# Perceiver layer with cross-attention, a state-space block and mixture of experts

A Trainium2 kernel in raw Bass, and a series of changes to it. Each change is traced through the code, then its result is given.

The kernel normalises 1024 tokens, runs cross-attention over 16 batches of 1601 context rows, then a state-space block and a routed expert block. Every phase is a block in which each engine has its own instruction stream, and counting semaphores order the streams. In attention each batch is cut into 13 tiles: the tensor engine makes key chunks, values, scores and output products, the vector engine takes maxima and subtracts them, the scalar engine applies Exp, and the GPSIMD engine folds row sums and scales values. The keys of batch n + 1 are made during batch n through the two ps_k banks, each chunk being read by the scalar engine (high part) and then the vector engine (low part). The expert phase gathers weights for 27 row tiles into three rotating buffers while the matmuls of earlier tiles run.

## The inputs

The reference program's inputs, by name, type and shape:

~~~text
x: float32 [16, 64, 256]
ctx_1024: float32 [16, 1601, 256]
L0_xattn_Wq: float32 [256, 256]
L0_xattn_bq: float32 [256]
L0_xattn_Wk: float32 [256, 256]
L0_xattn_bk: float32 [256]
L0_xattn_Wv: float32 [256, 256]
L0_xattn_bv: float32 [256]
L0_xattn_Wo: float32 [256, 256]
L0_xattn_bo: float32 [256]
L0_attn_W_in: float32 [1160, 256]
L0_attn_W_conv: float32 [512, 1, 4]
L0_attn_b_conv: float32 [512]
L0_attn_A_log: float32 [8, 64, 64]
L0_attn_D: float32 [8, 64]
L0_attn_dt_bias: float32 [8]
L0_attn_norm_w: float32 [512]
L0_attn_W_out: float32 [256, 512]
L0_ffn_Ws1: float32 [256, 1024]
L0_ffn_bs1: float32 [1024]
L0_ffn_Ws2: float32 [512, 256]
L0_ffn_bs2: float32 [256]
L0_ffn_We1: float32 [12, 256, 1536]
L0_ffn_be1: float32 [12, 1536]
L0_ffn_We2: float32 [12, 768, 256]
L0_ffn_be2: float32 [12, 256]
L0_ffn_Wr: float32 [256, 12]
L0_ffn_br: float32 [12]
~~~

## The kernel

This version passes the check below. Parts that the changes do not touch are left out, as marked.

~~~python
from contextlib import ExitStack
import numpy as np
import concourse.bass as bass
from concourse import mybir
F32 = mybir.dt.float32
F32R = mybir.dt.float32r
BF16 = mybir.dt.bfloat16
U32 = mybir.dt.uint32
ALU = mybir.AluOpType
ACT = mybir.ActivationFunctionType
AX_X = mybir.AxisListType.X
P = 128
NB, L, D = 16, 64, 256
TOK = NB * L
TT = TOK // P
KD = D // P
LN_EPS = 1e-5
S = 1601
H, DH = 16, 16
ROWS = [P] * (S // P) + [S % P]
NT = len(ROWS)
HC = P // DH
HQ = 4
KCH = [(0, 401), (401, 400), (801, 400), (1201, 400)]
NK = KD * len(KCH)
SLOTS = 5
SLOT = [k for _ in range(4) for k in range(4)] + [k for _ in range(2) for k in range(5)]
SUM_LAG = 2
LAG = 3
DI, NS, NH, HD = 512, 64, 8, 64
XC = DI // P
UNITS = P // 2
RMS_EPS = 1e-6
FAR = 2.0 ** 100
A_MIN = 1e-25
E, HR, HS = 12, 768, 512
TAU = 1.5
RTILES = (2 * TOK + E * (P - 1)) // P
BUFS = 3
# ... lines 40 to 48 left out
    def link(self, ins):
        self.did(ins)
        self.wait()
def load_inputs(nc, d, sb):
    with ExitStack() as ctx:
        loaded = ctx.enter_context(nc.semaphore("l_loaded"))
        made = ctx.enter_context(nc.semaphore("l_made"))
        chain = ctx.enter_context(nc.semaphore("l_chain"))
        block = ctx.enter_context(nc.Block())
        @block.sync
        def _(sp):
            sp.dma_start(sb["x"][:, :, :], d["x"].rearrange("(t p) d -> p t d", p=P)).then_inc(loaded, 16)
            sp.wait_ge(loaded, 16)
        @block.gpsimd
        def _(pool):
            c = Chain(pool, made)
            c.link(pool.memset(sb["ident"][:, :], 0.0))
            c.link(pool.memset(sb["hmask"][:, :], 1.0))
            c.link(pool.memset(sb["minus_half"][:, :], -0.5))
            c.link(pool.memset(sb["zeros"][:, :], 0.0))
            c.link(pool.affine_select(out=sb["ident"][:, :], in_=sb["ident"][:, :], compare_op=ALU.not_equal,
                                     fill=1.0, base=0, pattern=[[-1, P]], channel_multiplier=1))
            c.link(pool.affine_select(out=sb["hmask"][:, :], in_=sb["hmask"][:, :], compare_op=ALU.is_ge,
                                      fill=0.0, base=0, pattern=[[-DH, HC]], channel_multiplier=1))
            c.link(pool.affine_select(out=sb["hmask"][:, :], in_=sb["hmask"][:, :], compare_op=ALU.is_ge,
                                      fill=0.0, base=DH - 1, pattern=[[DH, HC]], channel_multiplier=-1))
        @block.vector
        def _(dve):
            dve.wait_ge(made, 7)
            for i in range(HQ):
                for c in range(KD):
                    ins = nc.vector.tensor_reduce(sb["qmask"][:, c * HQ + i:c * HQ + i + 1], sb["hmask"][:, i::HQ],
                                                  AX_X, ALU.add)
            ins.then_inc(chain, 1)
def layer_norm(nc, sb, tag, xln=None):
    with ExitStack() as ctx:
        stats = ctx.enter_context(nc.sbuf_tensor(f"{tag}_stats", [P, TT, 6], F32))
        mv = ctx.enter_context(nc.sbuf_tensor(f"{tag}_mv", [P, TT, 2], F32))
        vare = ctx.enter_context(nc.sbuf_tensor(f"{tag}_vare", [P, TT], F32))
        rstd = ctx.enter_context(nc.sbuf_tensor(f"{tag}_rstd", [P, TT], F32))
        if xln is None:
            xln = ctx.enter_context(nc.sbuf_tensor(f"{tag}_xln", [P, TT, D], F32))
        ps = ctx.enter_context(nc.psum_tensor(f"{tag}_ps", [P, 4, 512], F32))
        chain = ctx.enter_context(nc.semaphore(f"{tag}_chain"))
        var_ready = ctx.enter_context(nc.semaphore(f"{tag}_var_ready"))
        rstd_ready = ctx.enter_context(nc.semaphore(f"{tag}_rstd_ready"))
        xln_ready = ctx.enter_context(nc.semaphore(f"{tag}_xln_ready"))
        turned = ctx.enter_context(nc.semaphore(f"{tag}_turned"))
        copied = ctx.enter_context(nc.semaphore(f"{tag}_copied"))
        block = ctx.enter_context(nc.Block())
        @block.vector
        def _(dve):
            c = Chain(dve, chain)
            for t in range(TT):
                c.did(nc.vector.bn_stats(stats[:, t, :], sb["x"][:, t, :]))
            c.wait()
            for t in range(TT):
                c.did(nc.vector.bn_aggr(mv[:, t, :], stats[:, t, :]))
            c.wait()
            nc.vector.tensor_scalar(vare[:, :], mv[:, :, 1], LN_EPS, None, ALU.add).then_inc(var_ready, 1)
            dve.wait_ge(rstd_ready, 1)
            for t in range(TT):
                nc.vector.tensor_scalar(xln[:, t, :], sb["x"][:, t, :], mv[:, t, 0:1], rstd[:, t:t + 1],
                                        ALU.subtract, ALU.mult).then_inc(xln_ready, 1)
        @block.gpsimd
        def _(pool):
            pool.wait_ge(var_ready, 1)
            pool.tensor_tensor(rstd[:, :], vare[:, :], sb["minus_half"][:, :], ALU.pow).then_inc(rstd_ready, 1)
        @block.tensor
        def _(pe):
            for t in range(TT):
                pe.wait_ge(xln_ready, t + 1)
                if t >= 4:
                    pe.wait_ge(copied, t - 3)
                for c in range(KD):
                    ins = nc.tensor.transpose(ps[:, t % 4, c * P:(c + 1) * P], xln[:, t, c * P:(c + 1) * P],
                                              sb["ident"][:, :])
                ins.then_inc(turned, 1)
        @block.scalar
        def _(act):
            for t in range(TT):
                act.wait_ge(turned, t + 1)
                nc.scalar.copy(sb["xlnT"][:, :, t * P:(t + 1) * P],
                               ps[:, t % 4, 0:KD * P].rearrange("p (c s) -> p c s", c=KD)).then_inc(copied, 1)
# ... lines 133 to 144 left out
SSM_LOADS = 14
# ... lines 146 to 161 left out
def query_projection(nc, d, sb, a, m, ssm_loaded, slots_cleared):
    with ExitStack() as ctx:
        wq = ctx.enter_context(nc.sbuf_tensor("wq", [P, KD, D], F32))
        bq = ctx.enter_context(nc.sbuf_tensor("bq", [P, KD], F32))
        q = ctx.enter_context(nc.sbuf_tensor("q", [P, KD, TOK], F32))
        bqs = ctx.enter_context(nc.sbuf_tensor("bqs", [P, KD], F32))
        ps = ctx.enter_context(nc.psum_tensor("q_ps", [P, 4, 512], F32))
        loaded = ctx.enter_context(nc.semaphore("q_loaded"))
        rest = ctx.enter_context(nc.semaphore("q_rest"))
        scaled = ctx.enter_context(nc.semaphore("q_scaled"))
        done = ctx.enter_context(nc.semaphore("q_done"))
        high = ctx.enter_context(nc.semaphore("q_high"))
        made = ctx.enter_context(nc.semaphore("q_made"))
        block = ctx.enter_context(nc.Block())
        @block.gpsimd
        def _(pool):
            build_selectors(pool, m, made)
        @block.sync
        def _(sp):
            sp.dma_start(wq[:, :, :], d["wq"].rearrange("(c p) n -> p c n", p=P)).then_inc(loaded, 16)
            sp.dma_start(bq[:, :], d["bq"]).then_inc(loaded, 16)
            for name, t in (("wk", a["wk"]), ("wv", a["wv"]), ("wo", a["wo"])):
                sp.dma_start(t[:, :, :], d[name].rearrange("(c p) n -> p c n", p=P)).then_inc(rest, 16)
            sp.dma_start(a["bk"][:, :], d["bk"]).then_inc(rest, 16)
            sp.dma_start(a["bv"][:, :], d["bv"].partition_broadcast(P)).then_inc(rest, 16)
            sp.dma_start(a["bo"][:, :], d["bo"].partition_broadcast(P)).then_inc(rest, 16)
            load_ssm(sp, d, m, ssm_loaded)
            sp.dma_start(d["x_slots"].rearrange("(t p) d -> p t d", p=P),
                         sb["zeros"][:, :].unsqueeze(1).broadcast_to([P, RTILES, D])).then_inc(slots_cleared, 16)
            sp.wait_ge(rest, 96)
        @block.tensor
        def _(pe):
            pe.wait_ge(loaded, 32)
            for m in range(KD):
                for n in range(2):
                    for k in range(KD):
                        ins = nc.tensor.matmul(ps[:, 2 * m + n, :], wq[:, k, m * P:(m + 1) * P],
                                               sb["xlnT"][:, k, n * 512:(n + 1) * 512],
                                               start=(k == 0), stop=(k == KD - 1))
                    ins.then_inc(done, 1)
        @block.scalar
        def _(act):
            act.wait_ge(loaded, 32)
            nc.scalar.mul(bqs[:, :], bq[:, :], DH ** -0.5).then_inc(scaled, 1)
            act.wait_ge(scaled, 1)
            for j in range(2 * KD):
                m, n = j // 2, j % 2
                act.wait_ge(done, j + 1)
                nc.scalar.activation(q[:, m, n * 512:(n + 1) * 512], ps[:, j, :], ACT.Identity,
                                     bias=bqs[:, m:m + 1], scale=DH ** -0.5).then_inc(scaled, 1)
                act.wait_ge(scaled, j + 2)
                nc.scalar.copy(a["qTh"][:, m, n * 512:(n + 1) * 512], q[:, m, n * 512:(n + 1) * 512])\
                    .then_inc(high, 1)
        @block.vector
        def _(dve):
            for j in range(2 * KD):
                m, n = j // 2, j % 2
                dve.wait_ge(high, j + 1)
                part = a["qTh"][:, m, n * 512:(n + 1) * 512].bitcast(F32)
                nc.vector.tensor_tensor(a["qTl"][:, m, n * 512:(n + 1) * 512], q[:, m, n * 512:(n + 1) * 512],
                                        part, ALU.subtract)
def attention(nc, d, sb, a):
    with ExitStack() as ctx:
        def sbuf(name, shape, dt=F32):
            return ctx.enter_context(nc.sbuf_tensor(name, shape, dt))
        def sem(name):
            return ctx.enter_context(nc.semaphore(name))
# ... lines 229 to 231 left out
        prob = sbuf("prob", [P, SLOTS, H, L])
        mx = sbuf("mx", [P, SLOTS, H])
        vb = sbuf("vb", [P, SLOTS, D])
        half = sbuf("half", [P, 2, H, L // 2])
        z = sbuf("z", [P, 2, H])
        rz = sbuf("rz", [P, 2, H])
        vn = sbuf("vn", [P, SLOTS, D])
        otmp = sbuf("otmp", [P, KD, HQ, L])
        ps_s = [ctx.enter_context(nc.psum_tensor(f"ps_s{i}", [P, 2, 512], F32)) for i in range(2)]
        ps_v = ctx.enter_context(nc.psum_tensor("ps_v", [P, 512], F32))
        ps_k = [ctx.enter_context(nc.psum_tensor(f"ps_k{i}", [P, 512], F32)) for i in range(2)]
        ps_o = ctx.enter_context(nc.psum_tensor("ps_o", [P, 512], F32))
        ctx_loaded = [sem("ctx_loaded0"), sem("ctx_loaded1")]
        qbd_ready = sem("qbd_ready")
        k_product = sem("k_product")
        kh_ready = sem("kh_ready")
# ... lines 248 to 252 left out
        sub_ready = sem("sub_ready")
        exp_ready = sem("exp_ready")
        half_ready = sem("half_ready")
        z_ready = sem("z_ready")
        rz_ready = sem("rz_ready")
        vn_ready = sem("vn_ready")
        pv_done = sem("pv_done")
        o_ready = sem("o_ready")
        o_half = sem("o_half")
        o_read = sem("o_read")
        block = ctx.enter_context(nc.Block())
        def pairs(eng, batch, tail=None):
            for par in range(2):
                batch(par, par)
            with eng.Fori(1, NB // 2 - 1) as it:
                for par in range(2):
                    batch(it * 2 + par, par)
            for par in range(2):
                batch(NB - 2 + par, par)
            if tail:
                tail()
        def is_first(n):
            return isinstance(n, int) and n == 0
        def is_last(n):
            return isinstance(n, int) and n == NB - 1
        def before(t, par, back):
            i = (NT * par + t - back) % (2 * NT)
            return ROWS[i % NT], SLOT[i], i % 2
        @block.sync
        def _(sp):
            def batch(n, par):
                if not (isinstance(n, int) and n < 2):
                    sp.wait_ge(v_product, (n - 1) * NT)
                sp.dma_start(ctxT[par][:, :, :], d["ctxT"][n].rearrange("(c p) s -> p c s", p=P))\
                  .then_inc(ctx_loaded[par], 16)
            pairs(sp, batch)
        @block.gpsimd
        def _(pool):
            def spread_part(n, par, j):
                c, part = j // 2, j % 2
                src = (a["qTh"], a["qTl"])[part]
                pool.tensor_tensor(
                    qbd[par][part][:, c, :, :],
                    src[:, c, bass.ds(n * L, L)].bitcast(F32).unsqueeze(1).broadcast_to([P, HC, L]),
                    sb["hmask"][:, :].unsqueeze(2).broadcast_to([P, HC, L]), ALU.mult).then_inc(qbd_ready, 1)
            def scale_values(g, par, t):
                rows, slot, i = before(t, par, SUM_LAG)
# ... lines 300 to 307 left out
            def batch(n, par):
# ... lines 309 to 311 left out
                for t in range(NT):
                    g = n * NT + t
                    rows, slot, i = before(t, par, 0)
                    if not (isinstance(g, int) and g < SUM_LAG):
                        scale_values(g - SUM_LAG, par, t)
                    pool.wait_ge(exp_ready, g + 1)
                    if not (isinstance(g, int) and g < 2):
                        pool.wait_ge(z_ready, g - 1)
                    pool.tensor_tensor(half[0:rows, i, :, :], prob[0:rows, slot, :, 0:L // 2],
                                       prob[0:rows, slot, :, L // 2:L], ALU.add).then_inc(half_ready, 1)
                    if t in (5, 7, 9, 11) and not is_last(n):
                        spread_part(n + 1, 1 - par, (t - 5) // 2)
            def tail():
                for k in range(SUM_LAG):
                    scale_values(NB * NT - SUM_LAG + k, 0, k)
            pairs(pool, batch, tail)
        @block.scalar
        def _(act):
            def keys(n, par, j):
                m, (s0, w) = j % KD, KCH[j // KD]
                act.wait_ge(k_product, n * NK + j + 1)
                nc.scalar.activation(kT[par][0][:, m, s0:s0 + w], ps_k[j % 2][:, 0:w], ACT.Identity,
                                     bias=a["bk"][:, m:m + 1]).then_inc(kh_ready, 1)
            def batch(n, par):
                if is_first(n):
                    for j in range(NK):
                        keys(0, 0, j)
                for t in range(NT):
                    g = n * NT + t
                    rows, slot, _ = before(t, par, 0)
                    if t < NK and not is_last(n):
                        keys(n + 1, 1 - par, t)
                    act.wait_ge(sub_ready, g + 1)
                    nc.scalar.activation(prob[0:rows, slot, :, :], prob[0:rows, slot, :, :], ACT.Exp)\
                        .then_inc(exp_ready, 1)
            pairs(act, batch)
        @block.tensor
        def _(pe):
            def keys(n, par, j):
                m, (s0, w) = j % KD, KCH[j // KD]
                if j == 0:
                    pe.wait_ge(ctx_loaded[par], (n - par) * 8 + 16)
                if not (is_first(n) and j < 2):
                    pe.wait_ge(kT_ready, n * NK + j - 1)
                for k in range(KD):
                    ins = nc.tensor.matmul(ps_k[j % 2][:, 0:w], a["wk"][:, k, m * P:(m + 1) * P],
                                           ctxT[par][:, k, s0:s0 + w], start=(k == 0), stop=(k == KD - 1))
                ins.then_inc(k_product, 1)
            def values_product(g, n, par, t, back):
                rows, slot, i = before(t, par, back)
                tile = (NT * par + t - back) % NT
                pe.wait_ge(vn_ready, g + 1)
                if tile == 0 and not is_first(n):
                    pe.wait_ge(o_read, n)
                for q in range(H // HQ):
                    j, c = q % 2, q // 2
                    ins = nc.tensor.matmul(ps_o[64 * j:64 * j + 64, c * HQ * L:(c + 1) * HQ * L],
# ... lines 369 to 373 left out
            def batch(n, par):
# ... lines 375 to 377 left out
                for t in range(NT):
# ... lines 379 to 383 left out
                    for k in range(KD):
                        ins = nc.tensor.matmul(ps_v[0:rows, 0:D], ctxT[par][:, k, s0:s0 + rows],
                                               a["wv"][:, k, :], start=(k == 0), stop=(k == KD - 1))
                    ins.then_inc(v_product, 1)
                    if t == 0:
                        pe.wait_ge(kT_ready, n * NK + NK)
                        pe.wait_ge(qbd_ready, (n + 1) * 2 * KD)
                    if not (isinstance(g, int) and g < 2):
# ... lines 392 to 395 left out
                                                   qbd[par][qp][:, c, :, :].rearrange("p h l -> p (h l)"),
                                                   start=(kp == qp), stop=(kp == 1))
                    ins.then_inc(scores_ready, 1)
                    if t < NK and not is_last(n):
                        keys(n + 1, 1 - par, t)
                    if not (isinstance(g, int) and g < LAG):
                        values_product(g - LAG, n - 1 if t < LAG else n, par, t, LAG)
            def tail():
                for k in range(LAG):
                    values_product(NB * NT - LAG + k, NB - 1, 0, k, LAG)
            pairs(pe, batch, tail)
        @block.vector
        def _(dve):
            def sum_tile(g, par, t):
                rows, slot, i = before(t, par, SUM_LAG)
                dve.wait_ge(half_ready, g + 1)
                if not (isinstance(g, int) and g < 2):
                    dve.wait_ge(rz_ready, g - 1)
                nc.vector.tensor_reduce(z[0:rows, i, :], half[0:rows, i, :, :], AX_X, ALU.add).then_inc(z_ready, 1)
            def invert_tile(g, par, t):
                rows, slot, i = before(t, par, SUM_LAG)
                dve.wait_ge(z_ready, g + 1)
                if not (isinstance(g, int) and g < 2):
                    dve.wait_ge(vn_ready, g - 1)
                nc.vector.reciprocal(rz[0:rows, i, :], z[0:rows, i, :]).then_inc(rz_ready, 1)
            def take_output(n):
                o = ps_o[:, :].rearrange("p (c i l) -> p (c i) l", c=KD, i=HQ)
                dve.wait_ge(pv_done, n * NT + NT)
                if not is_first(n):
                    dve.wait_ge(o_read, n)
                nc.vector.tensor_tensor(
                    otmp[:, :, :, :].rearrange("p c i l -> p (c i) l"), o,
                    sb["qmask"][:, :].unsqueeze(2).broadcast_to([P, KD * HQ, L]), ALU.mult).then_inc(o_half, 1)
                dve.wait_ge(o_half, n + 1)
                nc.vector.tensor_reduce(a["oT"][:, :, bass.ds(n * L, L)],
                                        otmp[:, :, :, :].rearrange("p c i l -> p c l i"), AX_X, ALU.add)\
                    .then_inc(o_read, 1)
            def low_keys(n, par, j):
                m, (s0, w) = j % KD, KCH[j // KD]
                dve.wait_ge(kh_ready, n * NK + j + 1)
                nc.vector.scalar_tensor_tensor(out=kT[par][1][:, m, s0:s0 + w], in0=ps_k[j % 2][:, 0:w],
                                               scalar=a["bk"][:, m:m + 1],
                                               in1=kT[par][0][:, m, s0:s0 + w].bitcast(F32),
                                               op0=ALU.add, op1=ALU.subtract).then_inc(kT_ready, 1)
            def batch(n, par):
                if is_first(n):
                    for j in range(NK):
                        low_keys(0, 0, j)
                for t in range(NT):
# ... lines 445 to 448 left out
                    if summed:
                        sum_tile(g - SUM_LAG, par, t)
                    dve.wait_ge(v_product, g + 1)
                    if not early:
                        dve.wait_ge(vn_ready, g - 3)
# ... lines 454 to 457 left out
                    scores = ps_s[i][0:rows, :, :].rearrange("p c (h l) -> p (c h) l", h=HC)
                    dve.wait_ge(scores_ready, g + 1)
                    nc.vector.tensor_reduce(mx[0:rows, slot, :], scores, AX_X, ALU.max).then_inc(max_ready, 1)
                    if t < NK and not is_last(n):
                        low_keys(n + 1, 1 - par, t)
                    dve.wait_ge(max_ready, g + 1)
                    if not early:
                        dve.wait_ge(pv_done, g - 3)
                    nc.vector.tensor_tensor(prob[0:rows, slot, :, :], scores,
                                            mx[0:rows, slot, :].unsqueeze(2).broadcast_to([rows, H, L]),
                                            ALU.subtract).then_inc(sub_ready, 1)
                    if t == LAG - 1 and not is_first(n):
                        take_output(n - 1)
            def tail():
                for k in range(SUM_LAG):
                    g = NB * NT - SUM_LAG + k
                    sum_tile(g, 0, k)
                    invert_tile(g, 0, k)
                take_output(NB - 1)
            pairs(dve, batch, tail)
def output_projection(nc, sb, a):
    with ExitStack() as ctx:
        ps = ctx.enter_context(nc.psum_tensor("op_ps", [P, TT, 512], F32))
        biased = ctx.enter_context(nc.semaphore("op_biased"))
        done = ctx.enter_context(nc.semaphore("op_done"))
        block = ctx.enter_context(nc.Block())
        @block.tensor
        def _(pe):
            for t in range(TT):
                for c in range(KD):
                    ins = nc.tensor.matmul(ps[:, t, 0:D], a["oT"][:, c, t * P:(t + 1) * P], a["wo"][:, c, :],
                                           start=(c == 0), stop=(c == KD - 1))
                ins.then_inc(done, 1)
        @block.vector
        def _(dve):
            for t in range(TT):
                nc.vector.tensor_tensor(sb["x"][:, t, :], sb["x"][:, t, :], a["bo"][:, :], ALU.add).then_inc(biased, 1)
            for t in range(TT):
                dve.wait_ge(done, t + 1)
                dve.wait_ge(biased, t + 1)
                nc.vector.tensor_tensor(sb["x"][:, t, :], sb["x"][:, t, :], ps[:, t, 0:D], ALU.add)
def ssm_projections(nc, sb, m, loaded):
    with ExitStack() as ctx:
        def sbuf(name, shape, dt=F32):
            return ctx.enter_context(nc.sbuf_tensor(name, shape, dt))
        def sem(name):
            return ctx.enter_context(nc.semaphore(name))
# ... lines 505 to 509 left out
        ps = [ctx.enter_context(nc.psum_tensor(f"sp_ps{i}", [P, 2, 512], F32)) for i in range(4)]
# ... lines 511 to 527 left out
        def out_of(eng, j):
# ... lines 529 to 535 left out
            else:
                eng.wait_ge(z_ready, c + 1)
        def banks(j, rows=P):
            return ps[j % 4][0:rows, :, :].rearrange("p a s -> p (a s)")
# ... lines 540 to 546 left out
        def _(sp):
            for s in range(XC + 1):
                sp.wait_ge(lo_ready, s + 1)
                for i in range(3):
                    if s == 0:
                        sp.dma_start(m["dt3"][NH * i:NH * (i + 1), :], part[i][0:NH, 0, :]).then_inc(moved[0], 16)
                        continue
                    for q in range(4):
                        sp.dma_start(m["xs3"][32 * i:32 * i + 32, 4 * (s - 1) + q, :],
                                     part[i][32 * q:32 * q + 32, s % 2, :]).then_inc(moved[s % 2], 16)
            for i in range(2):
                sp.wait_ge(moved[i], 16 * sum(moves(s) for s in range(i, XC + 1, 2)))
# ... lines 559 to 574 left out
        def _(act):
            def conv_first(c):
# ... lines 577 to 579 left out
                nc.scalar.activation(conv[:, c % 2, :, :].rearrange("p b l -> p (b l)"), banks(c + 1), ACT.Identity,
                                     bias=m["convb"][:, c:c + 1], scale=m["convw"][:, c, 3:4]).then_inc(conv_bias, 1)
            def silu_x(c):
                act.wait_ge(conv_done, c + 1)
# ... lines 584 to 675 left out
def state_space(nc, sb, m):
    with ExitStack() as ctx:
        def sbuf(name, shape, dt=F32):
            return ctx.enter_context(nc.sbuf_tensor(name, shape, dt))
        def sem(name):
            return ctx.enter_context(nc.semaphore(name))
        DECAYS, INPS, STATES, SEEN = 2, 4, 4, 4
# ... lines 683 to 686 left out
        ps_dt = ctx.enter_context(nc.psum_tensor("ps_dt", [P, 2, 512], F32))
        ps_x = [ctx.enter_context(nc.psum_tensor(f"ps_x{i}", [P, 2, 512], F32)) for i in range(2)]
        ps_y = ctx.enter_context(nc.psum_tensor("ps_y", [P, 2, 512], F32))
# ... lines 690 to 700 left out
        FOLD_LAG = 4
# ... lines 702 to 743 left out
            def tail():
                for k in range(UNITS - FOLD_LAG, UNITS):
                    fold(XC - 1, k, (XC - 1) * UNITS + k)
            chunks(pe, chunk, tail)
        @block.scalar
        def _(act):
            def chunk(c):
                for k in range(UNITS):
                    q, j = order[k]
                    g = c * UNITS + k
                    if k % 32 == 0:
                        act.wait_ge(dt_ready, c * 2 + k // 32 + 1)
                    if has(c, k, DECAYS):
                        act.wait_ge(state_ready, g - DECAYS + 1)
                    nc.scalar.activation(decay[:, k % DECAYS, :], flat(ps_dt), ACT.Exp,
                                         scale=m["A"][:, bass.ds(c * UNITS + 16 * q + j, 1)]).then_inc(decay_ready, 1)
            chunks(act, chunk)
        @block.vector
        def _(dve):
            def scan(c, k, g):
# ... lines 764 to 767 left out
                nc.vector.tensor_tensor_scan(state[:, k % STATES, :], decay[:, k % DECAYS, :], inp[:, k % INPS, :],
                                             0.0, ALU.mult, ALU.add).then_inc(state_ready, 1)
            def take_output(c):
                dve.wait_ge(folded, c * UNITS + UNITS)
                x = m["xs"][:, bass.ds(c, 1), :].rearrange("p a s -> p (a s)")
                nc.vector.scalar_tensor_tensor(out=x, in0=x, scalar=m["dskip"][:, bass.ds(c, 1)], in1=flat(ps_y),
                                               op0=ALU.mult, op1=ALU.add).then_inc(y_skip, 1)
            def gate_output(c):
                dve.wait_ge(y_skip, c + 1)
                x = m["xs"][:, bass.ds(c, 1), :].rearrange("p a s -> p (a s)")
                y = m["yg"][:, bass.ds(c, 1), :].rearrange("p a s -> p (a s)")
                nc.vector.tensor_tensor(y, x, y, ALU.mult).then_inc(y_out, 1)
            def chunk(c):
                for k in range(UNITS):
# ... lines 782 to 794 left out
            def tail():
                scan(XC - 1, UNITS - 1, XC * UNITS - 1)
                take_output(XC - 1)
                gate_output(XC - 1)
            chunks(dve, chunk, tail)
        @block.gpsimd
        def _(pool):
            def chunk(c):
                for k in range(UNITS):
                    g = c * UNITS + k
                    pool.wait_ge(state_ready, g + 1)
                    if has(c, k, SEEN):
                        pool.wait_ge(folded, g - SEEN + 1)
                    pool.tensor_tensor(seen[:, k % SEEN, :], state[:, k % STATES, :], m["CT"][:, :], ALU.mult)\
                        .then_inc(seen_ready, 1)
            chunks(pool, chunk)
def ssm_output(nc, d, sb, m, f):
    with ExitStack() as ctx:
        ms = ctx.enter_context(nc.sbuf_tensor("so_ms", [P, TT], F32))
        rr = ctx.enter_context(nc.sbuf_tensor("so_rr", [P, TT], F32))
        ps_m = ctx.enter_context(nc.psum_tensor("so_ps_m", [P, 512], F32))
        ps = ctx.enter_context(nc.psum_tensor("so_ps", [P, 4, 512], F32))
        squared = ctx.enter_context(nc.semaphore("so_squared"))
        scaled = ctx.enter_context(nc.semaphore("so_scaled"))
        summed = ctx.enter_context(nc.semaphore("so_summed"))
        mean_ready = ctx.enter_context(nc.semaphore("so_mean_ready"))
        rr_ready = ctx.enter_context(nc.semaphore("so_rr_ready"))
        product = ctx.enter_context(nc.semaphore("so_product"))
        added = ctx.enter_context(nc.semaphore("so_added"))
        f["bias"] = ctx.enter_context(nc.sbuf_tensor("bias", [96, 2 * HR + D], F32))
        f["rounded"] = ctx.enter_context(nc.sbuf_tensor("rounded", [96, 2 * HR + D], BF16))
        cleared = ctx.enter_context(nc.semaphore("so_cleared"))
        made = ctx.enter_context(nc.semaphore("so_made"))
        left_ready = ctx.enter_context(nc.semaphore("so_left_ready"))
        part_ready = ctx.enter_context(nc.semaphore("so_part_ready"))
        block = ctx.enter_context(nc.Block())
        @block.sync
        def _(sp):
            load_experts(sp, d, f, cleared)
        @block.scalar
        def _(act):
            for c in range(XC):
                nc.scalar.activation(m["xs"][:, c, :], m["yg"][:, c, :], ACT.Square).then_inc(squared, 1)
            bias_parts_high(act, nc, f, left_ready, part_ready)
# ... lines 839 to 855 left out
        def _(dve):
            for c in range(XC):
                nc.vector.tensor_scalar(m["w_out"][:, c, :], m["w_out"][:, c, :], m["nw"][:, c:c + 1], None, ALU.mult)\
                    .then_inc(scaled, 1)
            dve.wait_ge(summed, 1)
            nc.vector.tensor_scalar(ms[:, :], ps_m[:, 0:TT], 1.0 / DI, RMS_EPS, ALU.mult, ALU.add)\
                .then_inc(mean_ready, 1)
            dve.wait_ge(rr_ready, 1)
            for t in range(TT):
                dve.wait_ge(product, t + 1)
                nc.vector.scalar_tensor_tensor(out=sb["x"][:, t, :], in0=ps[:, t % 4, 0:D], scalar=rr[:, t:t + 1],
                                               in1=sb["x"][:, t, :], op0=ALU.mult, op1=ALU.add).then_inc(added, 1)
        @block.gpsimd
        def _(pool):
            clear_biases(pool, f, cleared)
            build_routing(pool, f, made)
            pool.wait_ge(mean_ready, 1)
            pool.tensor_tensor(rr[:, :], ms[:, :], sb["minus_half"][:, :], ALU.pow).then_inc(rr_ready, 1)
            pool.wait_ge(rr_ready, 1)
            bias_parts_left(pool, f, left_ready, part_ready)
def load_experts(sp, d, f, cleared):
    sp.dma_start(f["wr"][:, :, :], d["wr"].rearrange("(c p) n -> p c n", p=P)).then_inc(f["wr_loaded"], 16)
    sp.dma_start(f["br"][:, :], d["br"].partition_broadcast(P)).then_inc(f["wr_loaded"], 16)
    sp.wait_ge(cleared, 1)
    for i in range(3):
        r = 32 * i
        sp.dma_start(f["bias"][r:r + E, 0:2 * HR], d["be1"]).then_inc(f["bias_loaded"], 16)
        sp.dma_start(f["bias"][r:r + E, 2 * HR:2 * HR + D], d["be2"]).then_inc(f["bias_loaded"], 16)
        sp.dma_start(f["bias"][r + E:r + E + 1, 0:2 * HS], d["bs1"]).then_inc(f["bias_loaded"], 16)
        sp.dma_start(f["bias"][r + E:r + E + 1, 2 * HR:2 * HR + D], d["bs2"]).then_inc(f["bias_loaded"], 16)
    sp.dma_start(f["ws1"][:, :, :], d["ws1"].rearrange("(c p) n -> p c n", p=P)).then_inc(f["ws_loaded"], 16)
    sp.dma_start(f["ws2"][:, :, :], d["ws2"].rearrange("(c p) n -> p c n", p=P)).then_inc(f["ws_loaded"], 16)
def clear_biases(pool, f, cleared):
    pool.memset(f["bias"][:, :], 0.0).then_inc(cleared, 1)
def build_routing(pool, f, made):
    def iota(out, pattern, mult=0):
        return pool.iota(out, pattern=pattern, base=0, channel_multiplier=mult, allow_small_or_imprecise_dtypes=True)
    c = Chain(pool, made)
# ... lines 894 to 909 left out
def bias_parts_high(act, nc, f, left_ready, part_ready):
    act.wait_ge(f["bias_loaded"], 16 * 12)
    nc.scalar.copy(f["rounded"][:, :], f["bias"][:, :]).then_inc(part_ready, 1)
    nc.scalar.copy(f["biases"][0:32, :], f["bias"][0:32, :])
    act.wait_ge(left_ready, 2)
    nc.scalar.copy(f["rounded"][:, :], f["bias"][:, :]).then_inc(part_ready, 1)
    nc.scalar.copy(f["biases"][32:64, :], f["bias"][32:64, :])
    act.wait_ge(left_ready, 3)
    nc.scalar.copy(f["biases"][64:96, :], f["bias"][64:96, :])
def bias_parts_left(pool, f, left_ready, part_ready):
    c = Chain(pool, left_ready)
    for i in range(2):
        pool.wait_ge(part_ready, i + 1)
        for r in range(32 * (i + 1), 96, 32):
            c.link(pool.tensor_tensor(f["bias"][r:r + 32, :], f["bias"][r:r + 32, :], f["rounded"][r:r + 32, :],
                                      ALU.subtract))
def experts(nc, d, sb, f):
    with ExitStack() as ctx:
        def sbuf(name, shape, dt=F32):
            return ctx.enter_context(nc.sbuf_tensor(name, shape, dt))
        def sem(name):
            return ctx.enter_context(nc.semaphore(name))
# ... lines 932 to 950 left out
        owner = sbuf("owner", [P, RTILES])
        weight_row_f = sbuf("weight_row_f", [P, RTILES])
        weight_row = sbuf("weight_row", [P, RTILES], U32)
        mine = sbuf("mine", [96, RTILES])
        sel = sbuf("sel_tile", [96, RTILES, P], BF16)
        w1 = [sbuf(f"w1_{b}", [P, KD * 2 * HR]) for b in range(BUFS)]
        w2 = [sbuf(f"w2_{b}", [P, HR // P * D]) for b in range(BUFS)]
# ... lines 958 to 964 left out
        ps_a = [ctx.enter_context(nc.psum_tensor(f"e_ps_a{i}", [P, 512], F32)) for i in range(2)]
        ps_g = [ctx.enter_context(nc.psum_tensor(f"e_ps_g{i}", [P, 512], F32)) for i in range(2)]
        ps_h = [ctx.enter_context(nc.psum_tensor(f"e_ps_h{i}", [P, 512], F32)) for i in range(2)]
        ps_y = ctx.enter_context(nc.psum_tensor("e_ps_y", [P, 512], F32))
        ps_x = ctx.enter_context(nc.psum_tensor("e_ps_x", [P, 512], F32))
        ps_l, ps_r = ps_x[:, D:D + TT * E], ps_x[:, D + TT * E:D + TT * E + (TT + 1) * E]
        chain, logits_ready = sem("e_chain"), sem("e_logits_ready")
        diff_ready, ex_ready = sem("e_diff_ready"), sem("e_ex_ready")
        taken_ready, rank_ready, mine_ready = sem("e_taken_ready"), sem("e_rank_ready"), sem("e_mine_ready")
        owner_ready, slot_ready, sel_ready = sem("e_owner_ready"), sem("e_slot_ready"), sem("e_sel_ready")
        scattered = sem("e_scattered")
        w_loaded = [[sem(f"e_w{m + 1}_loaded{b}") for b in range(BUFS)] for m in range(2)]
        x_loaded = [sem(f"e_x_loaded{b}") for b in range(BUFS)]
        y_stored = [sem(f"e_y_stored{b}") for b in range(BUFS)]
# ... lines 979 to 984 left out
        block = ctx.enter_context(nc.Block())
        def all_tiles(eng, one, tail=None, routed_only=False):
            if not routed_only:
                for t in range(TT):
# ... lines 989 to 997 left out
            if tail:
                tail()
        def known(v, below):
            return isinstance(v, int) and v < below
        def behind(kind, T, turn, b, half, back):
# ... lines 1003 to 1010 left out
        def _(sp):
            def load_x(T, turn, b):
                if not known(turn, 1):
                    sp.wait_ge(x_turned, T - TT - BUFS + 1)
                sp.dma_start(xg[b][:, :], d["x_slots"][bass.ds((T - TT) * P, P), :]).then_inc(x_loaded[b], 16)
            def one(kind, T, turn, b):
                if not (isinstance(turn, int) and turn == RTILES // BUFS - 1):
                    load_x(T + BUFS, turn + 1, b)
                sp.wait_ge(y_taken, T + 1)
                sp.dma_start(d["y_slots"][bass.ds((T - TT) * P, P), :], y[b][:, :]).then_inc(y_stored[b], 16)
            sp.wait_ge(scattered, 16 * 2 * TT)
            for b in range(BUFS):
                load_x(TT + b, 0, b)
# ... lines 1024 to 1027 left out
            sp.wait_ge(stored, 16 * TT)
        @block.gpsimd
        def _(pool):
            pool.wait_ge(f["slots_cleared"], 16)
            pool.wait_ge(slot_ready, 1)
            for t in range(TT):
                for i in range(2):
                    j = 2 * t + i
                    pool.indirect_dma_start(d["x_slots"][:, :],
                                            bass.IndirectOffsetOnAxis(ap=slot[:, j:j + 1], axis=0),
                                            f["xln"][:, t, :], None).then_inc(scattered, 16)
            pool.wait_ge(owner_ready, 1)
            for i in range(RTILES):
                for m, (w, used) in enumerate(((w1, values_done), (w2, down_done))):
                    if i >= BUFS:
                        pool.wait_ge(used, 2 * (TT + i - BUFS + 1))
                    pool.indirect_dma_start(w[i % BUFS][:, :], None, d[("we1", "we2")[m]][:, :],
                                            bass.IndirectOffsetOnAxis(ap=weight_row[:, i:i + 1], axis=0))\
                        .then_inc(w_loaded[m][i % BUFS], 16)
            for b in range(BUFS):
                pool.wait_ge(y_stored[b], 16 * RTILES // BUFS)
            for t in range(TT):
                for i in range(2):
# ... lines 1051 to 1055 left out
        def _(pe):
            def up(kind, T, turn, b, half):
# ... lines 1058 to 1061 left out
                else:
                    weights, rows = w1[b][:, :].rearrange("p (c n) -> p c n", c=KD), xT[b][:, :, :]
                    biases, n = sel[:, bass.ds(T - TT, 1), :].rearrange("p a s -> p (a s)"), 2 * HR
                    if half == 0:
                        pe.wait_ge(xT_ready, T - TT + 1)
                        pe.wait_ge(w_loaded[0][b], (turn + 1) * 16)
                        if known(T, TT + 1):
                            pe.wait_ge(sel_ready, 1)
# ... lines 1070 to 1086 left out
            def down(kind, T, turn, b, half):
# ... lines 1088 to 1093 left out
                if half == 0:
                    if kind == "routed":
                        pe.wait_ge(w_loaded[1][b], (turn + 1) * 16)
                    if not known(T, 1):
                        pe.wait_ge(y_taken, T)
                    nc.tensor.matmul(ps_y[:, 0:D], biases, f["biases"][:, 2 * HR:2 * HR + D], start=True, stop=False)
                pe.wait_ge(hidT_ready, q + 1)
                for c in range(chunks):
                    ins = nc.tensor.matmul(ps_y[:, 0:D], hidT[:, half, c * P:(c + 1) * P],
                                           weights[:, half * chunks + c, :], start=False,
                                           stop=(half == 1 and c == chunks - 1))
                ins.then_inc(down_done, 1)
            def turn_x(T, turn, b):
                pe.wait_ge(x_loaded[b], (turn + 1) * 16)
# ... lines 1108 to 1112 left out
                ins.then_inc(x_turned, 1)
            def one(kind, T, turn, b):
                for half in range(2):
                    up(kind, T, turn, b, half)
# ... lines 1117 to 1138 left out
            def tail():
                last, b = TT + RTILES - 1, BUFS - 1
                turn_hidden("routed", last, RTILES // BUFS - 1, b, 1)
                for half in range(2):
                    down("routed", last, RTILES // BUFS - 1, b, half)
# ... lines 1144 to 1174 left out
            def tail():
                take_turned("routed", TT + RTILES - 1, RTILES // BUFS - 1, BUFS - 1, 1)
# ... lines 1177 to 1269 left out
            def tail():
                take_y("routed", TT + RTILES - 1, RTILES // BUFS - 1, BUFS - 1)
                for t in range(TT):
                    dve.wait_ge(y_back[t], 32)
                    for i in range(2):
                        if i == 1:
                            c.wait()
                        ins = nc.vector.scalar_tensor_tensor(out=sb["x"][:, t, :], in0=back[:, t, i, :],
                                                             scalar=share[:, t, i:i + 1], in1=sb["x"][:, t, :],
                                                             op0=ALU.mult, op1=ALU.add)
                        if i == 0:
                            c.did(ins)
                    ins.then_inc(out_ready, 1)
            choose()
            all_tiles(dve, one, tail)
def perceiver_layer(nc, d):
    with ExitStack() as ctx:
        def sbuf(name, shape, dt=F32, to=ctx):
            return to.enter_context(nc.sbuf_tensor(name, shape, dt))
# ... lines 1289 to 1291 left out
        slots_cleared = ctx.enter_context(nc.semaphore("slots_cleared"))
        load_inputs(nc, d, sb)
        layer_norm(nc, sb, "ln1")
        f = {n: ctx.enter_context(nc.semaphore(n)) for n in ("wr_loaded", "bias_loaded", "ws_loaded")}
# ... lines 1296 to 1301 left out
        with ExitStack() as ssm:
            ssm_loaded = ssm.enter_context(nc.semaphore("ssm_loaded"))
# ... lines 1304 to 1328 left out
def kernel(**inputs):
# ... lines 1330 to 1356 left out
    for name, v in lay.items():
        v = _np.ascontiguousarray(v)
        arrays[f"in_{name}_dram"] = v
        d[name] = nc.dram_tensor(f"in_{name}_dram", v.shape, _mybir.dt.from_np(v.dtype), kind="ExternalInput").ap()
    d["out"] = nc.dram_tensor("out_0_dram", (TOK, D), _mybir.dt.float32, kind="ExternalOutput").ap()
    for name in ("x_slots", "y_slots"):
        d[name] = nc.dram_tensor(name, (RTILES * P, D), _mybir.dt.float32, kind="Internal").ap()
# ... lines 1364 to 1367 left out
~~~

## The check

Each version is built for the chip and then run in the instruction-level simulator with its race detector on. The run must end, and the outputs must be finite and agree with the reference within bounds. A version can fail by a data race (a PSUM bank conflict among them), a semaphore race, a deadlock, NaN or inf, wrong values, a read of memory that it has not written, or a refusal by the build. The simulator fills memory that was never written with NaN and refuses most reads of bytes that still belong to an earlier tile.

## Change 1, to the kernel above

~~~diff
--- before.py
+++ after.py
@@ -339,8 +339,8 @@
                 for t in range(NT):
                     g = n * NT + t
                     rows, slot, _ = before(t, par, 0)
-                    if t < NK and not is_last(n):
-                        keys(n + 1, 1 - par, t)
+                    if t >= NT - NK and not is_last(n):
+                        keys(n + 1, 1 - par, t - NT + NK)
                     act.wait_ge(sub_ready, g + 1)
                     nc.scalar.activation(prob[0:rows, slot, :, :], prob[0:rows, slot, :, :], ACT.Exp)\
                         .then_inc(exp_ready, 1)
~~~

The scalar engine's keys calls for the next batch move from the first NK tiles of a batch to the last NK, with the chunk index shifted to match. Two things are to be checked: whether each kh_ready count awaited in low_keys can be reached without a sub_ready that the vector engine sends only later, and whether ps_k[j % 2] keeps its chunk until keys and low_keys have both read it.

With NT = 13 and NK = 8 the scalar engine now calls `keys(n + 1, 1 - par, t - NT + NK)` first at t = 5, behind `act.wait_ge(sub_ready, g + 1)` for tiles 0 to 4. In batch 0 its eight opening calls leave kh_ready at 8. The vector engine still calls `low_keys(n + 1, 1 - par, t)` at t = 0, between the maximum and the subtraction, and that call waits for kh_ready at 1 * 8 + 0 + 1 = 9.

The ninth kh_ready needs the scalar engine at t = 5. The scalar engine stands at t = 0 and waits for sub_ready at 1. That increment belongs to the subtraction of tile 0, which is queued behind the vector engine's wait for kh_ready at 9. The circle is closed in batch 0. The tensor engine cannot open it: its product for chunk 0 needs kT_ready at 7 and finds 8, so the product exists but is not read.

ps_k[j % 2] itself is guarded. Chunk j's matmuls wait for kT_ready at n * NK + j - 1, which counts low_keys of chunk j - 2, and that call follows the same chunk's kh_ready.

Verdict: it deadlocks.

Result: the version deadlocked.

~~~text
DeadlockException: Deadlock detected!
simulate(): machine quiescent with 66 timeline(s) still parked — deadlock:
  core 0 I-1062: parked on SemWait { wait: SyncWait { sync_type: semaphore, id: 130, ant_name: Some("sub_ready"), wait_mode: sem_ge_imm, wait_value: Some(1), wait_reg: None }, receive_overhead_ns: 8 }
  core 0 I-1064: parked on DeviceAcquire { device: Engine { engine: Activation, component: WAIT_STAGE }, role: OTHER, parts: DeviceParts { mask: 65535, mode: 0 } }
  core 0 I-1066: parked on DeviceAcquire { device: Engine { engine: Activation, component: WAIT_STAGE }, role: OTHER, parts: DeviceParts { mask: 65535, mode: 0 } }
  core 0 I-1068: parked on DeviceAcquire { device: Engine { engine: Activation, component: WAIT_STAGE }, role: OTHER, parts: DeviceParts { mask: 65535, mode: 0 } }
[cut]
~~~

## Change 2, to the kernel above

~~~diff
--- before.py
+++ after.py
@@ -911,18 +911,21 @@
     act.wait_ge(f["bias_loaded"], 16 * 12)
     nc.scalar.copy(f["rounded"][:, :], f["bias"][:, :]).then_inc(part_ready, 1)
     nc.scalar.copy(f["biases"][0:32, :], f["bias"][0:32, :])
-    act.wait_ge(left_ready, 2)
+    act.wait_ge(left_ready, 1)
     nc.scalar.copy(f["rounded"][:, :], f["bias"][:, :]).then_inc(part_ready, 1)
     nc.scalar.copy(f["biases"][32:64, :], f["bias"][32:64, :])
-    act.wait_ge(left_ready, 3)
+    act.wait_ge(left_ready, 2)
     nc.scalar.copy(f["biases"][64:96, :], f["bias"][64:96, :])
 def bias_parts_left(pool, f, left_ready, part_ready):
-    c = Chain(pool, left_ready)
     for i in range(2):
         pool.wait_ge(part_ready, i + 1)
-        for r in range(32 * (i + 1), 96, 32):
-            c.link(pool.tensor_tensor(f["bias"][r:r + 32, :], f["bias"][r:r + 32, :], f["rounded"][r:r + 32, :],
-                                      ALU.subtract))
+        if i == 1:
+            pool.wait_ge(left_ready, 1)
+        lo = 32 * (i + 1)
+        for r in range(lo, 96, 32):
+            ins = pool.tensor_tensor(f["bias"][r:r + 32, :], f["bias"][r:r + 32, :], f["rounded"][r:r + 32, :],
+                                     ALU.subtract)
+        ins.then_inc(left_ready, 1)
 def experts(nc, d, sb, f):
     with ExitStack() as ctx:
         def sbuf(name, shape, dt=F32):
~~~

In bias_parts_left the Chain is dropped, so each round of subtractions raises left_ready once, on its last instruction, and bias_parts_high waits for counts 1 and 2. Two things are to be checked: whether left_ready at 1 covers the writes of both 32-row blocks of f["bias"] in the first round, and whether f["rounded"] is rewritten only after every subtraction of that round has read it.

In the first round lo is 32, so the loop makes two subtractions, on rows 32:64 and 64:96, and only the second carries `ins.then_inc(left_ready, 1)`. The Trainium skill, GPSIMD Engine Reference, states that a core starts its share of an instruction after finishing its share of the one before, and that an instruction completes when all eight cores are done and its writes have landed. The second completion therefore follows every core's share of the first, and left_ready at 1 covers rows 32:96. The two blocks are disjoint and need no wait between them.

The scalar engine's second copy into f["rounded"] stands behind `act.wait_ge(left_ready, 1)`, so both first-round subtractions have read the old contents. That copy raises part_ready to 2. The second round waits for it and for left_ready at 1, then makes one subtraction on rows 64:96 and raises left_ready to 2. Meanwhile the scalar engine copies rows 32:64, which are final, and it copies rows 64:96 into f["biases"] only after left_ready at 2. Two increments meet waits for 1 and 2.

Verdict: it passes the check.

Result: the version passed the check.

## Change 3, to the kernel above

~~~diff
--- before.py
+++ after.py
@@ -232,7 +232,8 @@
         prob = sbuf("prob", [P, SLOTS, H, L])
         mx = sbuf("mx", [P, SLOTS, H])
         vb = sbuf("vb", [P, SLOTS, D])
-        half = sbuf("half", [P, 2, H, L // 2])
+        half = sbuf("half", [P, H, L // 2])
+        quarter = sbuf("quarter", [P, 2, H, L // 4])
         z = sbuf("z", [P, 2, H])
         rz = sbuf("rz", [P, 2, H])
         vn = sbuf("vn", [P, SLOTS, D])
@@ -253,12 +254,13 @@
         sub_ready = sem("sub_ready")
         exp_ready = sem("exp_ready")
         half_ready = sem("half_ready")
+        quarter_ready = sem("quarter_ready")
         z_ready = sem("z_ready")
         rz_ready = sem("rz_ready")
         vn_ready = sem("vn_ready")
         pv_done = sem("pv_done")
         o_ready = sem("o_ready")
-        o_half = sem("o_half")
+        o_masked = sem("o_masked")
         o_read = sem("o_read")
         block = ctx.enter_context(nc.Block())
         def pairs(eng, batch, tail=None):
@@ -315,10 +317,15 @@
                     if not (isinstance(g, int) and g < SUM_LAG):
                         scale_values(g - SUM_LAG, par, t)
                     pool.wait_ge(exp_ready, g + 1)
+                    if not (isinstance(g, int) and g < 1):
+                        pool.wait_ge(quarter_ready, g)
+                    pool.tensor_tensor(half[0:rows, :, :], prob[0:rows, slot, :, 0:L // 2],
+                                       prob[0:rows, slot, :, L // 2:L], ALU.add).then_inc(half_ready, 1)
+                    pool.wait_ge(half_ready, g + 1)
                     if not (isinstance(g, int) and g < 2):
                         pool.wait_ge(z_ready, g - 1)
-                    pool.tensor_tensor(half[0:rows, i, :, :], prob[0:rows, slot, :, 0:L // 2],
-                                       prob[0:rows, slot, :, L // 2:L], ALU.add).then_inc(half_ready, 1)
+                    pool.tensor_tensor(quarter[0:rows, i, :, :], half[0:rows, :, 0:L // 4],
+                                       half[0:rows, :, L // 4:L // 2], ALU.add).then_inc(quarter_ready, 1)
                     if t in (5, 7, 9, 11) and not is_last(n):
                         spread_part(n + 1, 1 - par, (t - 5) // 2)
             def tail():
@@ -362,7 +369,7 @@
                 tile = (NT * par + t - back) % NT
                 pe.wait_ge(vn_ready, g + 1)
                 if tile == 0 and not is_first(n):
-                    pe.wait_ge(o_read, n)
+                    pe.wait_ge(o_masked, n)
                 for q in range(H // HQ):
                     j, c = q % 2, q // 2
                     ins = nc.tensor.matmul(ps_o[64 * j:64 * j + 64, c * HQ * L:(c + 1) * HQ * L],
@@ -408,10 +415,11 @@
         def _(dve):
             def sum_tile(g, par, t):
                 rows, slot, i = before(t, par, SUM_LAG)
-                dve.wait_ge(half_ready, g + 1)
+                dve.wait_ge(quarter_ready, g + 1)
                 if not (isinstance(g, int) and g < 2):
                     dve.wait_ge(rz_ready, g - 1)
-                nc.vector.tensor_reduce(z[0:rows, i, :], half[0:rows, i, :, :], AX_X, ALU.add).then_inc(z_ready, 1)
+                nc.vector.tensor_reduce(z[0:rows, i, :], quarter[0:rows, i, :, :], AX_X, ALU.add)\
+                    .then_inc(z_ready, 1)
             def invert_tile(g, par, t):
                 rows, slot, i = before(t, par, SUM_LAG)
                 dve.wait_ge(z_ready, g + 1)
@@ -425,8 +433,9 @@
                     dve.wait_ge(o_read, n)
                 nc.vector.tensor_tensor(
                     otmp[:, :, :, :].rearrange("p c i l -> p (c i) l"), o,
-                    sb["qmask"][:, :].unsqueeze(2).broadcast_to([P, KD * HQ, L]), ALU.mult).then_inc(o_half, 1)
-                dve.wait_ge(o_half, n + 1)
+                    sb["qmask"][:, :].unsqueeze(2).broadcast_to([P, KD * HQ, L]), ALU.mult).then_inc(o_masked, 1)
+            def fold_output(n):
+                dve.wait_ge(o_masked, n + 1)
                 nc.vector.tensor_reduce(a["oT"][:, :, bass.ds(n * L, L)],
                                         otmp[:, :, :, :].rearrange("p c i l -> p c l i"), AX_X, ALU.add)\
                     .then_inc(o_read, 1)
@@ -458,22 +467,25 @@
                     scores = ps_s[i][0:rows, :, :].rearrange("p c (h l) -> p (c h) l", h=HC)
                     dve.wait_ge(scores_ready, g + 1)
                     nc.vector.tensor_reduce(mx[0:rows, slot, :], scores, AX_X, ALU.max).then_inc(max_ready, 1)
-                    if t < NK and not is_last(n):
-                        low_keys(n + 1, 1 - par, t)
                     dve.wait_ge(max_ready, g + 1)
                     if not early:
                         dve.wait_ge(pv_done, g - 3)
                     nc.vector.tensor_tensor(prob[0:rows, slot, :, :], scores,
                                             mx[0:rows, slot, :].unsqueeze(2).broadcast_to([rows, H, L]),
                                             ALU.subtract).then_inc(sub_ready, 1)
+                    if t < NK and not is_last(n):
+                        low_keys(n + 1, 1 - par, t)
                     if t == LAG - 1 and not is_first(n):
                         take_output(n - 1)
+                    if t == LAG and not is_first(n):
+                        fold_output(n - 1)
             def tail():
                 for k in range(SUM_LAG):
                     g = NB * NT - SUM_LAG + k
                     sum_tile(g, 0, k)
                     invert_tile(g, 0, k)
                 take_output(NB - 1)
+                fold_output(NB - 1)
             pairs(dve, batch, tail)
 def output_projection(nc, sb, a):
     with ExitStack() as ctx:
~~~

The row sum gains a second folding step through quarter with half single-buffered, low_keys moves behind the subtraction, and take_output is split so that o_masked releases ps_o. Two things are to be checked: whether half is rewritten only after the quarter addition has read it, and whether o_masked at n means that ps_o has been read completely before batch n's first values_product writes it.

Tile g's addition into half stands behind `pool.wait_ge(quarter_ready, g)` from g = 1 on. quarter_ready rises once per tile, on the addition that reads half, so count g means that tiles 0 to g - 1 have been read. `pool.wait_ge(half_ready, g + 1)` then holds the second addition until the first has landed. quarter has two slots with i alternating; its write at g waits for z_ready at g - 1, the reduction of tile g - 2, which was the last to read that slot.

take_output(n - 1) runs at t = 2 of batch n. It waits for pv_done at 13n, reads all of ps_o in one tensor_tensor into otmp, and raises o_masked to n. fold_output reads otmp, not ps_o. values_product reaches tile 0 of batch n at t = 3 and waits for o_masked at n, so ps_o is free. otmp is rewritten by take_output(n) only after o_read at n, which fold_output(n - 1) raises at t = 3 of batch n.

low_keys behind the subtraction still finishes chunk t at tile t, while the tensor engine's keys at tile t awaits chunk t - 2.

Verdict: it passes the check.

Result: the version passed the check.

## Change 4, on top of change 2

~~~diff
--- before.py
+++ after.py
@@ -954,6 +954,7 @@
         owner = sbuf("owner", [P, RTILES])
         weight_row_f = sbuf("weight_row_f", [P, RTILES])
         weight_row = sbuf("weight_row", [P, RTILES], U32)
+        tile_row = [[sbuf(f"tile_row{m}_{b}", [P, 1], U32) for b in range(BUFS)] for m in range(2)]
         mine = sbuf("mine", [96, RTILES])
         sel = sbuf("sel_tile", [96, RTILES, P], BF16)
         w1 = [sbuf(f"w1_{b}", [P, KD * 2 * HR]) for b in range(BUFS)]
@@ -975,7 +976,7 @@
         diff_ready, ex_ready = sem("e_diff_ready"), sem("e_ex_ready")
         taken_ready, rank_ready, mine_ready = sem("e_taken_ready"), sem("e_rank_ready"), sem("e_mine_ready")
         owner_ready, slot_ready, sel_ready = sem("e_owner_ready"), sem("e_slot_ready"), sem("e_sel_ready")
-        scattered = sem("e_scattered")
+        scattered, row_ready = sem("e_scattered"), [sem("e_row_ready0"), sem("e_row_ready1")]
         w_loaded = [[sem(f"e_w{m + 1}_loaded{b}") for b in range(BUFS)] for m in range(2)]
         x_loaded = [sem(f"e_x_loaded{b}") for b in range(BUFS)]
         y_stored = [sem(f"e_y_stored{b}") for b in range(BUFS)]
@@ -1031,6 +1032,20 @@
             sp.wait_ge(stored, 16 * TT)
         @block.gpsimd
         def _(pool):
+            def take_row(m, T, turn, b):
+                if not known(turn, 1):
+                    pool.wait_ge(w_loaded[m][b], turn * 16)
+                pool.tensor_copy(tile_row[m][b][:, :], weight_row[:, bass.ds(T - TT, 1)]).then_inc(row_ready[m], 1)
+            def one(kind, T, turn, b):
+                for m, (w, used) in enumerate(((w1, values_done), (w2, down_done))):
+                    pool.wait_ge(row_ready[m], T - TT + 1)
+                    if not known(turn, 1):
+                        pool.wait_ge(used, T * 2 - 2 * BUFS + 2)
+                    if not (isinstance(T, int) and T == TT + RTILES - 1):
+                        take_row(m, T + 1, (turn if b < BUFS - 1 else turn + 1), (b + 1) % BUFS)
+                    pool.indirect_dma_start(w[b][:, :], None, d[("we1", "we2")[m]][:, :],
+                                            bass.IndirectOffsetOnAxis(ap=tile_row[m][b][:, :], axis=0))\
+                        .then_inc(w_loaded[m][b], 16)
             pool.wait_ge(f["slots_cleared"], 16)
             pool.wait_ge(slot_ready, 1)
             for t in range(TT):
@@ -1040,13 +1055,9 @@
                                             bass.IndirectOffsetOnAxis(ap=slot[:, j:j + 1], axis=0),
                                             f["xln"][:, t, :], None).then_inc(scattered, 16)
             pool.wait_ge(owner_ready, 1)
-            for i in range(RTILES):
-                for m, (w, used) in enumerate(((w1, values_done), (w2, down_done))):
-                    if i >= BUFS:
-                        pool.wait_ge(used, 2 * (TT + i - BUFS + 1))
-                    pool.indirect_dma_start(w[i % BUFS][:, :], None, d[("we1", "we2")[m]][:, :],
-                                            bass.IndirectOffsetOnAxis(ap=weight_row[:, i:i + 1], axis=0))\
-                        .then_inc(w_loaded[m][i % BUFS], 16)
+            for m in range(2):
+                take_row(m, TT, 0, 0)
+            all_tiles(pool, one, routed_only=True)
             for b in range(BUFS):
                 pool.wait_ge(y_stored[b], 16 * RTILES // BUFS)
             for t in range(TT):
~~~

The unrolled weight gathers become a body run by all_tiles, with each tile's indices first copied by take_row into a rotating tile_row buffer. Two things are to be checked: whether tile_row[m][b] is rewritten only after the gather that reads it has finished, and whether the waits on values_done and down_done keep w1[b] and w2[b] intact until their last matmul for every T.

`take_row` for turn 1 and later waits for w_loaded[m][b] at turn * 16. Each gather that reads tile_row[m][b] adds 16 to that semaphore, so the count stands for the gathers of turns 0 to turn - 1. The gather of the new turn cannot add to it early: it waits for row_ready[m] at T - TT + 1, which this very copy raises. With one gather per buffer in flight, the full count means the old indices are no longer needed. The copy made in the body for T belongs to T + 1 and waits for the gather of T - 2, issued two bodies before, so it is not waiting on itself.

`T * 2 - 2 * BUFS + 2` equals 2T - 4. Buffer b last served tile T - 3, and T counts the eight shared tiles first. down raises down_done once per half, so tile T - 3 brings it to 2 * (T - 2) = 2T - 4. up is also called for two halves, and the removed line asks the same of values_done: with i = T - TT, 2 * (TT + i - BUFS + 1) is 2T - 4. At T = 11 this is 18, the end of tile 8. Turn 0 fills unused buffers.

Verdict: it passes the check.

Result: the version passed the check.

## Change 5, to the kernel above

~~~diff
--- before.py
+++ after.py
@@ -21,7 +21,7 @@
 NT = len(ROWS)
 HC = P // DH
 HQ = 4
-KCH = [(0, 401), (401, 400), (801, 400), (1201, 400)]
+KCH = [(i * 267, min(267, S - i * 267)) for i in range(6)]
 NK = KD * len(KCH)
 SLOTS = 5
 SLOT = [k for _ in range(4) for k in range(4)] + [k for _ in range(2) for k in range(5)]
@@ -458,14 +458,14 @@
                     scores = ps_s[i][0:rows, :, :].rearrange("p c (h l) -> p (c h) l", h=HC)
                     dve.wait_ge(scores_ready, g + 1)
                     nc.vector.tensor_reduce(mx[0:rows, slot, :], scores, AX_X, ALU.max).then_inc(max_ready, 1)
-                    if t < NK and not is_last(n):
-                        low_keys(n + 1, 1 - par, t)
                     dve.wait_ge(max_ready, g + 1)
                     if not early:
                         dve.wait_ge(pv_done, g - 3)
                     nc.vector.tensor_tensor(prob[0:rows, slot, :, :], scores,
                                             mx[0:rows, slot, :].unsqueeze(2).broadcast_to([rows, H, L]),
                                             ALU.subtract).then_inc(sub_ready, 1)
+                    if t < NK and not is_last(n):
+                        low_keys(n + 1, 1 - par, t)
                     if t == LAG - 1 and not is_first(n):
                         take_output(n - 1)
             def tail():
~~~

KCH becomes six chunks of at most 267 columns, and the vector engine calls low_keys after the subtraction instead of before it. Two things are to be checked: whether the chunks cover all S columns once and their NK steps fit in the NT tiles of a batch, and whether every kT_ready count the tensor engine awaits can be reached with low_keys behind the waits on max_ready and pv_done.

The six starts are 0, 267, 534, 801, 1068 and 1335. Five widths are 267 and the last is 1601 - 1335 = 266, so each of the S columns lies in exactly one chunk, and 267 fp32 values fit the 512 of ps_k[j % 2]. NK is 2 * 6 = 12, and `t < NK` finds a step for every chunk within NT = 13 tiles.

At tile t, with g = n * NT + t, the tensor engine's keys waits for kT_ready at (n + 1) * 12 + t - 1. That is chunk t - 2, done by low_keys at the vector engine's tile t - 2. In front of it stands the subtraction of tile g - 2. Its max_ready comes from the vector engine's own maximum; its pv_done count, g - 5, comes from values_product of tile g - 6, which the tensor engine issued at step g - 3. kh_ready for chunk t - 2 is raised by the scalar engine before its sub_ready wait of that tile, from a product made at tensor step t - 2.

For t = 0 and 1 the counts name chunks of the batch before, whose last low_keys is at tile 11, or in the opening loop for batch 0. Every awaited count rests on earlier steps.

Verdict: it passes the check.

Result: the version passed the check.

## Change 6, on top of change 4

~~~diff
--- before.py
+++ after.py
@@ -1035,7 +1035,8 @@
             def take_row(m, T, turn, b):
                 if not known(turn, 1):
                     pool.wait_ge(w_loaded[m][b], turn * 16)
-                pool.tensor_copy(tile_row[m][b][:, :], weight_row[:, bass.ds(T - TT, 1)]).then_inc(row_ready[m], 1)
+                pool.tensor_tensor(tile_row[m][b][:, :], weight_row[:, bass.ds(T - TT, 1)], sb["zeros"][:, 0:1].bitcast(U32),
+                                   ALU.add).then_inc(row_ready[m], 1)
             def one(kind, T, turn, b):
                 for m, (w, used) in enumerate(((w1, values_done), (w2, down_done))):
                     pool.wait_ge(row_ready[m], T - TT + 1)
~~~

In take_row the tensor_copy of a weight_row column into tile_row is replaced by a GPSIMD tensor_tensor add of that column and a column of sb["zeros"] read as U32. Two things are to be checked: whether the add leaves in tile_row exactly the index held in weight_row, and whether sb["zeros"] is still allocated and holds zero bits on all P partitions when take_row runs.

weight_row and tile_row are both allocated as U32, and `sb["zeros"][:, 0:1].bitcast(U32)` gives the second input that same dtype without converting its bits. The Trainium skill, GPSIMD Engine Reference, states that an add whose two inputs and output share one 32-bit integer dtype is an exact, wrapping integer add there, outside the fp32 path of other elementwise work. Index plus zero is therefore the index, bit for bit. The increment of row_ready[m] sits on this add, so the gather's wait at T - TT + 1 still covers the write.

load_inputs fills the tensor with `pool.memset(sb["zeros"][:, :], 0.0)` on all its rows inside a link, which waits for the write; fp32 0.0 is the zero word. The call `load_inputs(nc, d, sb)` stands directly inside `with ExitStack() as ctx:` and in front of the nested `with ExitStack() as ssm:`, so a tensor live there belongs to ctx and lasts through the layer. query_projection uses it as the source that clears x_slots, with P partitions and D columns, and slots_cleared is awaited before take_row runs. No printed line writes it again, so column 0 supplies zero bits on 128 partitions.

Verdict: it passes the check.

Result: the version passed the check.
